# A change to a kernel

A Trainium2 kernel in raw Bass. Each change is traced through the code before it is run; then its result is given, and at the end why.

## The inputs

The reference program's inputs, by name, type and shape:

~~~text
L0_attn_a_x: float32 [2, 1024, 128]
L0_attn_a_time_maa_x: float32 [1, 1, 128]
L0_attn_a_time_maa_w: float32 [1, 1, 128]
L0_attn_a_time_maa_k: float32 [1, 1, 128]
L0_attn_a_time_maa_v: float32 [1, 1, 128]
L0_attn_a_time_maa_r: float32 [1, 1, 128]
L0_attn_a_maa_w1: float32 [128, 128]
L0_attn_a_maa_w2: float32 [4, 32, 128]
L0_attn_a_decay_w1: float32 [128, 64]
L0_attn_a_decay_w2: float32 [64, 128]
L0_attn_a_time_decay: float32 [1, 1, 128]
L0_attn_a_time_faaaa: float32 [1, 16, 1, 1, 8]
L0_attn_a_Wr: float32 [128, 128]
L0_attn_a_Wk: float32 [128, 128]
L0_attn_a_Wv: float32 [128, 128]
L0_attn_a_Wo: float32 [128, 128]
L0_attn_a_ln_g: float32 [128]
L0_attn_a_ln_b: float32 [128]
L0_attn_b_w_qkv: float32 [3072, 128]
L0_attn_b_w_out: float32 [128, 1024]
L0_attn_b_b_out: float32 [128]
L0_ffn_gate_w: float32 [128, 32]
L0_ffn_shared_gate_w: float32 [128, 256]
L0_ffn_shared_up_w: float32 [128, 256]
L0_ffn_shared_down_w: float32 [256, 128]
L0_ffn_routed_gate_w: float32 [32, 128, 256]
L0_ffn_routed_up_w: float32 [32, 128, 256]
L0_ffn_routed_down_w: float32 [32, 256, 128]
~~~

## The kernel

This version passes the check below. Parts that the changes do not touch are left out, as marked.

~~~python
from contextlib import ExitStack
import concourse.bass as bass
from concourse import mybir
F32 = mybir.dt.float32
BF16 = mybir.dt.bfloat16
I32 = mybir.dt.int32
U32 = mybir.dt.uint32
ALU = mybir.AluOpType
ACT = mybir.ActivationFunctionType
AX = mybir.AxisListType.X
P = 128
C = 128
BATCH = 2
SEQ = 1024
TOK = BATCH * SEQ
TILES = TOK // P
CHUNK = 512
CT = CHUNK // P
STEPS = TOK // CHUNK
HALVES = SEQ // CHUNK
EPS = 1e-5
ARENA = 23808
BACK_AT = ARENA - TOK
HEADS_A = 16
N_A = C // HEADS_A
DECAY = 64
MIX = 32
HEADS_B = 16
D_B = 64
PAIRS = HEADS_B * D_B // P
LEVELS = 5
QK = 3 * CHUNK
TILES_B = QK // P
EXPERTS = 32
INNER = 256
WROW = 2 * INNER + INNER // P * C
SLOT_ROWS = 32
SLOTS = 96
SIDE = P // SLOT_ROWS
RUNS = SLOTS * SLOT_ROWS // P
ROW = C + 1
ROUNDER = 2.0 ** 23
assert SLOTS >= TOK // SLOT_ROWS + EXPERTS - 1 and RUNS % 8 == 0
CONST = {}
_at = 0
for _n, _w in [("ident", P), ("head_ones", P), ("later", P), ("expert_rank", EXPERTS),
               ("tile_reset", EXPERTS * TILES), ("slot_no", SLOTS), ("tile_start", TILES),
               ("mask_causal", 32), ("mask_block", 32), ("half", TILES), ("pick", N_A * P)]:
    CONST[_n] = (_at, _w)
    _at += _w
CONST_COLS = _at
class Chain:
    def __init__(self, eng, sem):
        self.eng, self.sem, self.n, self.moving = eng, sem, 0, 0
    def __call__(self, ins):
        ins.then_inc(self.sem, 1)
        self.n += 1
        self.eng.wait_ge(self.sem, self.moving + self.n)
    def enter(self, i, per):
        self.moving, self.start, self.per = i * per, self.n, per
    def leave(self, times):
        assert self.n - self.start == self.per, (self.n - self.start, self.per)
        self.moving, self.n = 0, self.start + self.per * times
def hybrid_block(nc, w, out):
    with ExitStack() as ctx:
        def sb(name, shape, dt=F32):
            return ctx.enter_context(nc.sbuf_tensor(name, shape, dt))
        def sem(name):
            return ctx.enter_context(nc.semaphore(name))
        psum = ctx.enter_context(nc.psum_tensor("psum", [P, 8 * 512], F32))
        bank = [psum[:, i * 512:i * 512 + 512] for i in range(8)]
        experts = sb("experts", [P, EXPERTS * WROW])
        x_tok = sb("x_tok", [P, TOK])
        const = sb("const", [P, CONST["pick"][0]])
        vectors = sb("vectors", [P, 9])
        gate_w = sb("gate_w", [P, EXPERTS])
        shared_up = sb("shared_up", [P, 2 * INNER])
        shared_down = sb("shared_down", [P, INNER // P * C])
        zeros = sb("zeros", [P, C])
        place_col = sb("place_col", [P, 1])
        spare = sb("spare", [P, RUNS])
        exact_bf = sb("exact_bf", [P, 2 * P], BF16)
        ones_bf, later_bf = exact_bf[:, 0:P], exact_bf[:, P:2 * P]
        attend_bf = sb("attend_bf", [P, 2 * P], BF16)
        mask_bf, pair_bf = attend_bf[:, 0:P], attend_bf[:, P:2 * P]
        masks = sem("masks")
        stat = sb("stat", [P, 4 * CT])
        arena = sb("arena", [P, ARENA])
        used = [0]
        def carve(n):
            at = used[0]
            used[0] += n
            assert used[0] <= ARENA, used[0]
            return arena[:, at:at + n]
        def constant(name):
            at, width = CONST[name]
            return const[:, at:at + width]
        ident = constant("ident")
        (maa_x, maa_w, maa_k, maa_v, maa_r, t_decay, faaaa, ln_g, ln_b) = (vectors[:, i:i + 1] for i in range(9))
        sorted_x = [nc.dram_tensor(f"sorted_x{k}", (RUNS * P, ROW), F32, kind="Internal").ap() for k in range(2)]
        y_tok = nc.dram_tensor("y_tok", (TOK + RUNS * P, C), F32, kind="Internal").ap()
        loaded, loaded_later, loaded_turned = sem("loaded"), sem("loaded_later"), sem("loaded_turned")
        loaded_x, loaded_experts = sem("loaded_x"), sem("loaded_experts")
        ids = sem("ids")
        zero_row, zeroed, stored = sem("zero_row"), sem("zeroed"), sem("stored")
        dve_chain, act_chain, pool_chain = sem("dve_chain"), sem("act_chain"), sem("pool_chain")
        ln_var, ln_rstd = sem("ln_var"), sem("ln_rstd")
        def tiles_of(ap):
            return ap.rearrange("p (a b) -> p a b", b=C)
        def over(col):
            return col.unsqueeze(2).to_broadcast([P, CT, C])
        mean, var, rstd = (stat[:, CT * i:CT * i + CT] for i in range(3))
        def norm_first(dve, chain, src, centred, square):
            chain(dve.reduce_sum(mean, src, AX))
            chain(dve.scalar_tensor_tensor(tiles_of(centred), over(mean), -1.0 / C, src, ALU.mult, ALU.add))
            chain(dve.tensor_tensor(square, centred, centred, ALU.mult))
            chain(dve.reduce_sum(var, tiles_of(square), AX))
            dve.tensor_scalar(var, var, 1.0 / C, EPS, ALU.mult, ALU.add).then_inc(ln_var, 1)
        def norm_last(dve, centred, target, n):
            dve.wait_ge(ln_rstd, n + 1)
            return dve.tensor_tensor(tiles_of(target), tiles_of(centred), over(rstd), ALU.mult)
        def norm(dve, chain, src, centred, square, target, n, free):
            norm_first(dve, chain, src, centred, square)
            free()
            return norm_last(dve, centred, target, n)
        def norm_power(pool, n, var=var, rstd=rstd):
            pool.wait_ge(ln_var, n + 1)
            pool.tensor_tensor(rstd, var, constant("half")[:, 0:CT], ALU.pow).then_inc(ln_rstd, 1)
        w1 = carve(4 * MIX)
        w1_now, w1_before = carve(4 * MIX), carve(4 * MIX)
        w2 = carve(C)
        dw1 = carve(DECAY)
        dw2 = carve(C)
        dw2_mean = carve(C)
        wrkvo = carve(4 * C)
        wv_turned, wo_turned = carve(C), carve(C)
        ln_turned = carve(2)
        a_heads, a_spread, a_rows = carve(P), carve(2 * P), carve(2 * P)
        a_decay = carve(1)
        a_bn, a_stats = carve(CT * 6), [[carve(2 * CT) for _ in range(STEPS)] for _ in range(2)]
        a_rstd, a_shift = ([[carve(CT) for _ in range(STEPS)] for _ in range(2)] for _ in range(2))
        a_xn, a_yn = carve(CHUNK), carve(CHUNK)
        F_ROWS_AT, F_SMALL_AT = used[0], ARENA - 400
        a_x = [carve(CHUNK + 1) for _ in range(2)]
        a_xx, a_mix, a_th = carve(CHUNK), carve(CHUNK), carve(CHUNK)
        a_t = [carve(CHUNK) for _ in range(4)]
        F_ROWS_END = used[0]
        a_d = carve(CHUNK)
        a_k, a_v, a_r = ([carve(CHUNK) for _ in range(2)] for _ in range(3))
        a_kv, a_g = [carve(CHUNK) for _ in range(4)], [carve(CHUNK) for _ in range(4)]
        a_state = carve(N_A * (CHUNK + 1)).rearrange("p (m t) -> p m t", m=N_A)
        a_ruk, a_diag, a_y, a_ynt = (carve(CHUNK) for _ in range(4))
        assert used[0] <= F_SMALL_AT, used[0]
        s = {n: sem("a_" + n) for n in (
            "heads weights mixers spread rows_in rows decay_in decay_mean decay_exp var rstd shift var_y rstd_y shift_y xn xt xs xx "
            "mix_in mix wf tw shifted tv hidden th dlog d proj rkv rowed kv state g picked ruk diag_in diag dv dvacc "
            "y yt yn yn_t yn_copied o added").split()}
        XT_BANK, DECAYS, WIDE, YB, OB = bank[0], bank[1], bank[2:6], bank[6], bank[7]
        MIX_BANK = WIDE[3]
        HALF = N_A // 2
        def after(eng, signal, count):
            if count > 0:
                eng.wait_ge(signal, count)
        def turned(columns):
            return columns.rearrange("p (h q j) -> p j q h", q=2, j=4)
# ... lines 166 to 183 left out
            def mix_out(c):
                pe.wait_ge(s["mix"], c + 1)
                after(pe, s["kv"], N_A * (c - 1) + HALF)
                for f in range(4):
                    i = pe.matmul(WIDE[f][:, :], w2[f * MIX:f * MIX + MIX, :], a_mix[f * MIX:f * MIX + MIX, :],
                                  start=True, stop=True)
                i.then_inc(s["wf"], 1)
            def decay_hidden(c):
                pe.wait_ge(s["tw"], 2 * c + 1)
                after(pe, s["decay_exp"], c)
                after(pe, s["diag"], c - 1)
                after(pe, s["added"], c - 2)
                pe.matmul(OB[0:DECAY, :], dw1, a_x[c % 2][:, 1:CHUNK + 1], start=True, stop=False)
                pe.matmul(OB[0:DECAY, :], dw1, a_t[0], start=False, stop=True).then_inc(s["hidden"], 1)
            def decay_out(c):
                pe.wait_ge(s["th"], c + 1)
                pe.matmul(OB[:, :], dw2_mean[0:DECAY, :], a_th[0:DECAY, :], start=True, stop=True).then_inc(s["dlog"], 1)
# ... lines 201 to 232 left out
            def add_diagonal(c):
                pe.wait_ge(s["dv"], c + 1)
                pe.matmul(YB[:, :], ident, a_diag, start=False, stop=False).then_inc(s["dvacc"], 1)
            def diagonal(c):
                pe.wait_ge(s["ruk"], c + 1)
                pe.wait_ge(s["decay_exp"], min(c + 2, STEPS))
                after(pe, s["added"], c - 1)
                pe.matmul(OB[:, :], a_heads, a_ruk, start=True, stop=True).then_inc(s["diag_in"], 1)
            def turn_y(c):
                pe.wait_ge(s["y"], c + 1)
                pe.wait_ge(s["xs"], min(c + 4, STEPS))
                after(pe, s["yn_copied"], c)
                for t in range(CT):
                    i = pe.transpose(XT_BANK[:, t * P:t * P + P], a_y[:, t * P:t * P + P], ident)
                i.then_inc(s["yt"], 1)
            def turn_back(c):
                pe.wait_ge(s["yn"], c + 1)
                for t in range(CT):
                    i = pe.transpose(XT_BANK[:, t * P:t * P + P], a_yn[:, t * C:t * C + C], ident)
                i.then_inc(s["yn_t"], 1)
# ... lines 253 to 278 left out
            def keep_busy(c, n):
                after(pe, s["y"], c)
                for _ in range(n):
                    pe.matmul(YB[:, :], ident, wrkvo, start=True, stop=True)
# ... lines 283 to 334 left out
            def norm_x(c):
                act.wait_ge(s["shift"], c + 1)
                after(act, s["xt"], c)
                for t in range(CT):
                    i = act.activation(a_xn[:, t * C:t * C + C], x_tok[:, c * CHUNK + t * C:c * CHUNK + t * C + C],
                                       ACT.Identity, scale=a_rstd[0][c][:, t:t + 1], bias=a_shift[0][c][:, t:t + 1])
                i.then_inc(s["xn"], 1)
# ... lines 342 to 350 left out
            def mix(c):
                act.wait_ge(s["mix_in"], c + 1)
                after(act, s["wf"], c)
                act.activation(a_mix, MIX_BANK[:, :], ACT.Tanh).then_inc(s["mix"], 1)
            def shift_mixed(c):
                act.wait_ge(s["wf"], c + 1)
                after(act, s["proj"], 3 * c)
                for f in (2, 3):
                    act.activation(a_t[f], WIDE[f][:, :], ACT.Identity, bias=(maa_v, maa_r)[f - 2]).then_inc(s["shifted"], 1)
            def hidden(c):
                act.wait_ge(s["hidden"], c + 1)
                after(act, s["dlog"], c)
                act.activation(a_th[0:DECAY, :], OB[0:DECAY, :], ACT.Tanh).then_inc(s["th"], 1)
            def decay_log(c):
                act.wait_ge(s["dlog"], c + 1)
                after(act, s["d"], c)
                act.activation(a_d, OB[:, :], ACT.Exp, bias=a_decay[:, 0:1]).then_inc(s["decay_exp"], 1)
            def decay(c):
                act.wait_ge(s["decay_exp"], c + 1)
                after(act, s["state"], N_A * c)
                act.activation(DECAYS[:, :], a_d, ACT.Exp, scale=-1.0).then_inc(s["d"], 1)
# ... lines 372 to 382 left out
            def copy_diagonal(c):
                act.wait_ge(s["diag_in"], c + 1)
                after(act, s["dvacc"], c)
                act.activation(a_diag, OB[:, :], ACT.Copy).then_inc(s["diag"], 1)
            def copy_y(c):
                act.wait_ge(s["picked"], 2 * c + 2)
                act.wait_ge(s["dvacc"], c + 1)
                after(act, s["yt"], c)
                act.activation(a_y, YB[:, :], ACT.Copy).then_inc(s["y"], 1)
            def norm_y(c):
                act.wait_ge(s["shift_y"], c + 1)
                after(act, s["yn_t"], c)
                for t in range(CT):
                    i = act.activation(a_yn[:, t * C:t * C + C], XT_BANK[:, t * C:t * C + C],
                                       ACT.Identity, scale=a_rstd[1][c][:, t:t + 1], bias=a_shift[1][c][:, t:t + 1])
                i.then_inc(s["yn"], 1)
# ... lines 399 to 472 left out
            def power(which, c, seen):
                pool.wait_ge(s[("var", "var_y")[which]], seen)
                pool.tensor_tensor(a_rstd[which][c], a_stats[which][c][:, 1:2 * CT:2], constant("half")[:, 0:CT], ALU.pow)\
                    .then_inc(s[("rstd", "rstd_y")[which]], 1)
            def difference(c):
                pool.wait_ge(s["xs"], c + 1)
                after(pool, s["tw"], 2 * c)
                after(pool, s["tv"], 2 * c)
                x = a_x[c % 2]
                pool.tensor_tensor(a_xx, x[:, 0:CHUNK], x[:, 1:CHUNK + 1], ALU.subtract).then_inc(s["xx"], 1)
            def mixed(c, f):
                pool.wait_ge(s["shifted"], 2 * c + f - 1)
                pool.wait_ge(s["xx"], c + 1)
                pool.tensor_tensor(a_t[f], a_t[f], a_xx, ALU.mult).then_inc(s["tv"], 1)
            def products(c):
                pool.wait_ge(s["rkv"], 3 * c + 3)
                after(pool, s["diag_in"], c)
                pool.tensor_tensor(a_ruk, a_r[c % 2], a_k[c % 2], ALU.mult).then_inc(s["ruk"], 1)
            def weigh(c, m):
                pool.wait_ge(s["state"], N_A * c + m + 1)
                after(pool, s["picked"], 2 * c + (m >= HALF))
                pool.tensor_tensor(a_g[m % HALF], a_r[c % 2], a_state[:, m, 0:CHUNK], ALU.mult).then_inc(s["g"], 1)
            def diagonal(c):
                pool.wait_ge(s["diag"], c + 1)
                pool.tensor_tensor(a_diag, a_diag, a_v[c % 2], ALU.mult).then_inc(s["dv"], 1)
# ... lines 498 to 550 left out
            def shift(which, c, seen):
                dve.wait_ge(s[("rstd", "rstd_y")[which]], seen)
                dve.scalar_tensor_tensor(a_shift[which][c], a_stats[which][c][:, 0:2 * CT:2], -1.0, a_rstd[which][c],
                                         ALU.mult, ALU.mult).then_inc(s[("shift", "shift_y")[which]], 1)
            def mixed(c, f):
                dve.wait_ge(s["wf"], c + 1)
                dve.wait_ge(s["xx"], c + 1)
                after(dve, s["proj"], 3 * c)
                dve.scalar_tensor_tensor(a_t[f], WIDE[f][:, :], (maa_w, maa_k)[f], a_xx, ALU.add, ALU.mult)\
                   .then_inc(s["tw"], 1)
# ... lines 561 to 568 left out
            def key_value(c, m):
                if m % HALF == 0:
                    dve.wait_ge(s["rkv"], 3 * c + 2)
                    dve.wait_ge(s["rowed"], 2 * c + m // HALF + 1)
                after(dve, s["state"], N_A * c + m - HALF + 1)
                dve.tensor_tensor(a_kv[m % HALF], a_k[c % 2], WIDE[m % HALF][:, :], ALU.mult).then_inc(s["kv"], 1)
            def scan(c, m):
                if m == 0:
                    dve.wait_ge(s["d"], c + 1)
                dve.wait_ge(s["kv"], N_A * c + m + 1)
                dve.tensor_tensor_scan(a_state[:, m, 1:CHUNK + 1], DECAYS[:, :], a_kv[m % HALF], a_state[:, m, 0:1],
                                       ALU.mult, ALU.add).then_inc(s["state"], 1)
            def add_output(c):
                dve.wait_ge(s["o"], c + 1)
                chunk = x_tok[:, c * CHUNK:c * CHUNK + CHUNK]
                dve.tensor_tensor(chunk, chunk, OB[:, :], ALU.add).then_inc(s["added"], 1)
# ... lines 585 to 643 left out
                if back:
                    shift(1, c - 1, c)
                if now:
                    for m in range(HALF, N_A):
                        scan(c, m)
                if c == STEPS - 1:
                    front_shift(dve, 0, 1)
                if c == STEPS:
                    front_shift(dve, 0, 2)
                    route(dve, chain, 0, 1)
                    add_output(c - 1)
            dve.wait_ge(s["added"], STEPS)
            return chain
        used[0] = 0
        f_gated = [carve(CHUNK) for _ in range(2)]
        f_h = [carve(CHUNK) for _ in range(2)]
        f_upto, f_place = (carve(EXPERTS * TILES) for _ in range(2))
        f_tiles, f_first, f_upto_slot, f_ones, f_slot_cmp = (carve(EXPERTS) for _ in range(5))
        f_slot_col, f_slot_row, f_place_row = carve(1), carve(SLOTS), carve(TILES)
        assert used[0] <= F_ROWS_AT, used[0]
        used[0] = F_ROWS_AT
        f_xs = carve(TILES * ROW).rearrange("p (i c) -> p i c", c=ROW)
        f_xt = carve(TOK)
        assert used[0] <= F_ROWS_END, used[0]
        f_one_hot = sb("one_hot", [P, EXPERTS * TILES], BF16)
        f_slot_at, f_row = sb("slot_at", [P, SLOTS], I32), sb("row", [P, TILES], U32)
        f_to = sb("to", [P, RUNS], U32)
        f_gx = [carve(ROW) for _ in range(8)]
        f_gxt = [carve(P) for _ in range(2)]
        f_sg, f_sh = ([a[:, i * INNER:i * INNER + INNER] for i in range(2)] for a in f_gated)
        f_sht = [f_h[0][:, i * INNER:i * INNER + INNER] for i in range(2)]
        f_gy = [carve(C) for _ in range(4)]
        f_w = [carve(WROW) for _ in range(6)]
        f_w_act, f_w_dve = ([carve(WROW) for _ in range(5)] for _ in range(2))
        assert used[0] <= F_SMALL_AT, used[0]
        used[0] = F_SMALL_AT
        f_bn, f_stats = carve(CT * 6), [carve(2 * CT) for _ in range(STEPS)]
        f_rstd, f_shift = ([carve(CT) for _ in range(STEPS)] for _ in range(2))
        f_best, f_score, f_rank = carve(TILES), carve(TILES), carve(CT)
        f_pick = [carve(CT * EXPERTS) for _ in range(2)]
        f_back = arena[:, BACK_AT:ARENA]
        LN_F, LN_B = [0, 2 * STEPS], STEPS
        signals = ("ids shift xn xt xt_copied logits best scored scaled counts rank placed slot_col slot_row rows shared gated h y_shared down "
                   "gx_t gxt gu sg sh sh_t sht y y_copied to w_act w_dve").split()
        t = {n: sem("f_" + n) for n in signals}
        PER = {n: RUNS for n in signals}
        PER.update({n: STEPS for n in "shift xn xt xt_copied logits best scored scaled y_shared down".split()})
        PER.update({n: 1 for n in "ids counts rank placed slot_col slot_row rows".split()})
        PER.update(shared=4 * STEPS, gated=2 * STEPS, h=2 * STEPS)
        gathered = [sem(f"f_gathered{c}") for c in range(STEPS)]
        scattered, returned = sem("f_scattered"), [sem(f"f_returned{j}") for j in range(4)]
        slot_in, w_slot = [sem(f"f_slot_in{j}") for j in range(8)], [sem(f"f_w_slot{j}") for j in range(6)]
        def front_done(eng, k, name, count):
            if count > 0:
                eng.wait_ge(t[name], PER[name] * k + count)
        def front_bank(c):
            return bank[2 + c % 2]
        def part_of(col, c, width=CT):
            return col[:, c * width:c * width + width]
        def front_statistics(dve, chain, c):
            for i in range(CT):
                ins = dve.bn_stats(f_bn[:, 6 * i:6 * i + 6], x_tok[:, c * CHUNK + i * C:c * CHUNK + i * C + C])
            chain(ins)
            for i in range(CT):
                ins = dve.bn_aggr(f_stats[c][:, 2 * i:2 * i + 2], f_bn[:, 6 * i:6 * i + 6])
            chain(ins)
            var = f_stats[c][:, 1:2 * CT:2]
            dve.tensor_scalar(var, var, EPS, None, ALU.add).then_inc(ln_var, 1)
        def front_power(pool, k, c):
            norm_power(pool, c + LN_F[k], f_stats[c][:, 1:2 * CT:2], f_rstd[c])
        def front_shift(dve, k, c):
            dve.wait_ge(ln_rstd, LN_F[k] + c + 1)
            dve.scalar_tensor_tensor(f_shift[c], f_stats[c][:, 0:2 * CT:2], -1.0, f_rstd[c], ALU.mult, ALU.mult)\
               .then_inc(t["shift"], 1)
        def front_norm(act, k, c):
            front_done(act, k, "shift", c + 1)
            for i in range(CT):
                ins = act.activation(f_xs[:, c * CT + i, 0:C], x_tok[:, c * CHUNK + i * C:c * CHUNK + i * C + C],
                                     ACT.Identity, scale=f_rstd[c][:, i:i + 1], bias=f_shift[c][:, i:i + 1])
            ins.then_inc(t["xn"], 1)
        def front_turn(pe, k, c):
            front_done(pe, k, "xn", c + 1)
            front_done(pe, k, "best", c - 1)
            for i in range(CT):
                mm = pe.transpose(front_bank(c)[:, i * P:i * P + P], f_xs[:, c * CT + i, 0:C], ident)
            mm.then_inc(t["xt"], 1)
        def front_copy(act, k, c):
            front_done(act, k, "xt", c + 1)
            act.activation(f_xt[:, c * CHUNK:c * CHUNK + CHUNK], front_bank(c)[:, :], ACT.Copy).then_inc(t["xt_copied"], 1)
        def front_logits(pe, k, c):
            front_done(pe, k, "xt_copied", c + 1)
            for i in range(CT):
                mm = pe.matmul(front_bank(c)[:, i * EXPERTS:i * EXPERTS + EXPERTS],
                               f_xt[:, c * CHUNK + i * P:c * CHUNK + i * P + P], gate_w[:, :], start=True, stop=True)
            mm.then_inc(t["logits"], 1)
        def route(dve, chain, k, c):
            front_done(dve, k, "logits", c + 1)
            logit = front_bank(c)[:, 0:CT * EXPERTS].rearrange("p (i e) -> p i e", e=EXPERTS)
            best = part_of(f_best, c)
            wide = lambda a: a.unsqueeze(2).to_broadcast([P, CT, EXPERTS])
            is_best, key = (a.rearrange("p (i e) -> p i e", e=EXPERTS) for a in f_pick)
            falling = constant("expert_rank").unsqueeze(1).to_broadcast([P, CT, EXPERTS])
            chain(dve.reduce_max(best, logit, AX))
            chain(dve.tensor_tensor(is_best, logit, wide(best), ALU.is_ge))
            chain(dve.tensor_tensor(key, is_best, falling, ALU.mult))
            chain(dve.reduce_max(f_rank, key, AX))
            dve.tensor_tensor(
                f_one_hot[:, :].rearrange("p (e i) -> p i e", e=EXPERTS)[:, c * CT:c * CT + CT, :],
                falling, wide(f_rank), ALU.is_equal).then_inc(t["best"], 1)
            front_done(dve, k, "best", c + 1)
        def front_score(act, k, c):
            front_done(act, k, "best", c + 1)
            act.activation(part_of(f_score, c), part_of(f_best, c), ACT.Sigmoid).then_inc(t["scored"], 1)
        def front_scale(pool, k, c):
            front_done(pool, k, "xt", c + 1)
            front_done(pool, k, "scored", c + 1)
            rows = f_xs[:, c * CT:c * CT + CT, 0:C]
            pool.tensor_tensor(rows, rows, part_of(f_score, c).unsqueeze(2).to_broadcast([P, CT, C]), ALU.mult)\
                .then_inc(t["scaled"], 1)
        def row_ids(dve):
            dve.tensor_scalar(f_xs[:, :, C], constant("tile_start"), place_col[:, 0:1], None, ALU.add).then_inc(t["ids"], 1)
        def f_pe(pe, k):
            def done(eng, name, count):
                if count > 0:
                    eng.wait_ge(t[name], PER[name] * k + count)
            if k == 0:
                front_turn(pe, k, 2)
                front_logits(pe, k, 2)
            else:
                front_turn(pe, k, 0)
                front_turn(pe, k, 1)
                front_logits(pe, k, 0)
                front_logits(pe, k, 1)
                front_turn(pe, k, 2)
                front_logits(pe, k, 2)
            front_turn(pe, k, 3)
            front_logits(pe, k, 3)
            done(pe, "best", STEPS)
            pe.wait_ge(zero_row, 2)
            pe.matmul(bank[1][:, :], ones_bf, f_one_hot[:, :], start=True, stop=True).then_inc(t["counts"], 1)
            pe.matmul(bank[0][:, :], later_bf, f_one_hot[:, :], start=True, stop=True).then_inc(t["rank"], 1)
            def shared_in(c):
                done(pe, "h", 2 * c)
                for n in (0, 2, 1, 3):
                    pe.matmul(bank[2 + n][:, :], shared_up[:, n * P:n * P + P], f_xt[:, c * CHUNK:c * CHUNK + CHUNK],
                              start=True, stop=True).then_inc(t["shared"], 1)
            def shared_out(c):
                done(pe, "h", 2 * c + 2)
                done(pe, "down", c)
                for i in range(CT):
                    for half in range(2):
                        mm = pe.matmul(bank[6][:, i * C:i * C + C], f_h[half][:, i * P:i * P + P],
                                       shared_down[:, half * C:half * C + C], start=(half == 0), stop=(half == 1))
                mm.then_inc(t["y_shared"], 1)
            for c in range(STEPS):
                shared_in(c)
                if c == 0:
                    done(pe, "slot_col", 1)
                    pe.matmul(bank[7][0:1, 0:P], f_slot_col, ident, start=True, stop=True).then_inc(t["slot_row"], 1)
                shared_out(c)
            done(pe, "placed", 1)
            done(pe, "down", STEPS)
            done(pe, "rows", 1)
            pe.wait_ge(loaded_experts, 16 * EXPERT_LOADS)
            expert_at = {}
            def find(s):
                expert_at[s] = pe.value_load(f_slot_at[0:1, SIDE * s:SIDE * s + 1], min_val=0, max_val=(EXPERTS - 1) * WROW)
            def side_weights(s, at, n):
                return (experts[:, bass.ds(expert_at[s] + at, n)], f_w_act[s % 5][:, at:at + n],
                        f_w_dve[s % 5][:, at:at + n], f_w[s % 6][:, at:at + n])
            def turn_in(s):
                pe.wait_ge(slot_in[s % 8], 16 * (RUNS // 8 * k + s // 8 + 1))
                pe.transpose(bank[s % 2][:, 0:P], f_gx[s % 8][:, 0:C], ident).then_inc(t["gx_t"], 1)
            def gate_up(s):
                done(pe, "gxt", s + 1)
                done(pe, "w_act", s + 1)
                done(pe, "w_dve", s + 1)
                pe.wait_ge(w_slot[s % 6], 16 * (RUNS // 6 * k + s // 6 + 1))
                for j, weights in enumerate(side_weights(s, 0, 2 * INNER)):
                    rows = slice(SLOT_ROWS * j, SLOT_ROWS * j + SLOT_ROWS)
                    mm = pe.matmul(bank[2 + s % 2][rows, :], f_gxt[s % 2][:, rows], weights, start=True, stop=True)
                mm.then_inc(t["gu"], 1)
            def turn_h(s):
                done(pe, "sh", s + 1)
                for half in range(2):
                    part = slice(half * P, half * P + P)
                    mm = pe.transpose(bank[4 + s % 2][:, part], f_sh[s % 2][:, part], ident)
                mm.then_inc(t["sh_t"], 1)
            def down(s):
                done(pe, "sht", s + 1)
                done(pe, "y_copied", s - 1)
                for half in range(2):
                    for j, weights in enumerate(side_weights(s, 2 * INNER + half * C, C)):
                        rows = slice(half * P + SLOT_ROWS * j, half * P + SLOT_ROWS * j + SLOT_ROWS)
                        mm = pe.matmul(bank[6 + s % 2][SLOT_ROWS * j:SLOT_ROWS * j + SLOT_ROWS, 0:C], f_sht[s % 2][:, rows],
                                       weights, start=(half == 0), stop=(half == 1))
                mm.then_inc(t["y"], 1)
            for s in range(-1, RUNS + 2):
                if 0 <= s < RUNS:
                    find(s)
                if s + 1 < RUNS:
                    turn_in(s + 1)
                if 0 <= s < RUNS:
                    gate_up(s)
                if 0 <= s - 2:
                    down(s - 2)
                if 0 <= s - 1 < RUNS:
                    turn_h(s - 1)
        def f_act(act, k):
            def done(eng, name, count):
                if count > 0:
                    eng.wait_ge(t[name], PER[name] * k + count)
            if k == 0:
                front_norm(act, k, 2)
                front_copy(act, k, 2)
                front_score(act, k, 0)
                front_score(act, k, 1)
                front_norm(act, k, 3)
            else:
                front_norm(act, k, 0)
                front_norm(act, k, 1)
                front_copy(act, k, 0)
                front_norm(act, k, 2)
                front_copy(act, k, 1)
                front_norm(act, k, 3)
                front_score(act, k, 0)
                front_copy(act, k, 2)
                front_score(act, k, 1)
            front_copy(act, k, 3)
            front_score(act, k, 2)
            front_score(act, k, 3)
            for c in range(STEPS):
                for n in range(2):
                    done(act, "shared", 4 * c + 2 * n + 1)
                    done(act, "h", 2 * (c - 1) + n + 1)
                    act.activation(f_gated[n], bank[2 + n][:, :], ACT.Silu).then_inc(t["gated"], 1)
            def copy_in(s):
                done(act, "gx_t", s + 1)
                done(act, "gu", s - 1)
                act.activation(f_gxt[s % 2], bank[s % 2][:, 0:P], ACT.Copy).then_inc(t["gxt"], 1)
            def gate(s):
                done(act, "gu", s + 1)
                done(act, "sh", s - 1)
                act.activation(f_sg[s % 2], bank[2 + s % 2][:, 0:INNER], ACT.Silu).then_inc(t["sg"], 1)
            def copy_y(s):
                done(act, "y", s + 1)
                after(act, returned[s % 4], 16 * (RUNS // 4 * k + s // 4))
                act.activation(f_gy[s % 4], bank[6 + s % 2][:, 0:C], ACT.Copy).then_inc(t["y_copied"], 1)
            def copy_weights(s):
                done(act, "y", s - 4)
                at = act.value_load(f_slot_at[0:1, SIDE * s + 1:SIDE * s + 2], min_val=0, max_val=(EXPERTS - 1) * WROW)
                act.activation(f_w_act[s % 5], experts[:, bass.ds(at, WROW)], ACT.Copy).then_inc(t["w_act"], 1)
# ... lines 896 to 902 left out
                if 0 <= s and s + 2 < RUNS:
                    copy_weights(s + 2)
                if 0 <= s < RUNS:
                    gate(s)
                if 0 <= s - 2:
                    copy_y(s - 2)
        def f_dve(dve, chain, k):
            def done(eng, name, count):
                if count > 0:
                    eng.wait_ge(t[name], PER[name] * k + count)
            if k == 0:
                front_statistics(dve, chain, 3)
                route(dve, chain, k, 2)
                front_shift(dve, k, 3)
            else:
                front_statistics(dve, chain, 0)
                front_statistics(dve, chain, 1)
                front_shift(dve, k, 0)
                front_statistics(dve, chain, 2)
                front_shift(dve, k, 1)
                row_ids(dve)
                front_statistics(dve, chain, 3)
                front_shift(dve, k, 2)
                route(dve, chain, k, 0)
                front_shift(dve, k, 3)
                route(dve, chain, k, 1)
                route(dve, chain, k, 2)
            chain(dve.memset(f_ones, 1.0))
            route(dve, chain, k, 3)
            by = lambda a: a.rearrange("p (e i) -> p e i", e=EXPERTS)
            spread = lambda a: a.unsqueeze(2).to_broadcast([P, EXPERTS, TILES])
            done(dve, "counts", 1)
            chain(dve.tensor_tensor_scan(f_upto, constant("tile_reset"), bank[1][:, :], 0.0, ALU.mult, ALU.add))
            chain(dve.tensor_scalar(f_tiles, by(f_upto)[:, :, TILES - 1], SLOT_ROWS / 2 - 0.5, 1.0 / SLOT_ROWS,
                                    ALU.add, ALU.mult))
            chain(dve.tensor_scalar(f_tiles, f_tiles, ROUNDER, None, ALU.add))
            chain(dve.tensor_scalar(f_tiles, f_tiles, ROUNDER, None, ALU.subtract))
            chain(dve.tensor_tensor_scan(f_upto_slot, f_ones, f_tiles, 0.0, ALU.mult, ALU.add))
            chain(dve.tensor_tensor(f_first, f_upto_slot, f_tiles, ALU.subtract))
            chain(dve.tensor_scalar(f_first, f_first, float(SLOT_ROWS), None, ALU.mult))
            done(dve, "rank", 1)
            chain(dve.tensor_tensor(f_place, f_upto, bank[0][:, :], ALU.add))
            chain(dve.tensor_tensor(by(f_place), by(f_place), spread(f_first), ALU.add))
            chain(dve.tensor_tensor(f_place, f_place, f_one_hot[:, :], ALU.mult))
            chain(dve.reduce_sum(f_place_row, f_place.rearrange("p (e i) -> p i e", e=EXPERTS), AX))
            dve.tensor_copy(f_row[:, :], f_place_row).then_inc(t["placed"], 1)
            def product_shared(c):
                done(dve, "y_shared", c)
                for n in range(2):
                    done(dve, "shared", 4 * c + 2 * n + 2)
                    done(dve, "gated", 2 * c + n + 1)
                    dve.tensor_tensor(f_h[n], f_gated[n], bank[4 + n][:, :], ALU.mult).then_inc(t["h"], 1)
            def add_shared(c):
                chunk = x_tok[:, c * CHUNK:c * CHUNK + CHUNK]
                done(dve, "y_shared", c + 1)
                dve.tensor_tensor(chunk, chunk, bank[6][:, :], ALU.add).then_inc(t["down"], 1)
            chain(dve.tensor_scalar(f_slot_cmp, f_upto_slot, place_col[:, 0:1], None, ALU.is_le))
            chain(dve.reduce_sum(f_slot_col, f_slot_cmp, AX))
            dve.tensor_scalar(f_slot_col, f_slot_col, EXPERTS - 1.0, None, ALU.min).then_inc(t["slot_col"], 1)
            product_shared(0)
            done(dve, "slot_row", 1)
            chain(dve.tensor_scalar(f_slot_row[0:1, :], bank[7][0:1, 0:SLOTS], float(WROW), None, ALU.mult))
            dve.tensor_copy(f_slot_at[0:1, :], f_slot_row[0:1, :]).then_inc(t["rows"], 1)
            for c in range(STEPS):
                add_shared(c)
                if c + 1 < STEPS:
                    product_shared(c + 1)
            def product(s):
                done(dve, "sg", s + 1)
                done(dve, "sh_t", s - 1)
                dve.tensor_tensor(f_sh[s % 2], f_sg[s % 2], bank[2 + s % 2][:, INNER:2 * INNER], ALU.mult)\
                   .then_inc(t["sh"], 1)
            def copy_h(s):
                done(dve, "sh_t", s + 1)
                done(dve, "y", s - 1)
                dve.tensor_copy(f_sht[s % 2], bank[4 + s % 2][:, 0:INNER]).then_inc(t["sht"], 1)
            def copy_weights(s):
                done(dve, "y", s - 4)
                at = dve.value_load(f_slot_at[0:1, SIDE * s + 2:SIDE * s + 3], min_val=0, max_val=(EXPERTS - 1) * WROW)
                dve.tensor_copy(f_w_dve[s % 5], experts[:, bass.ds(at, WROW)]).then_inc(t["w_dve"], 1)
            done(dve, "rows", 1)
            dve.wait_ge(loaded_experts, 16 * EXPERT_LOADS)
            for s in range(2):
                copy_weights(s)
            for s in range(0, RUNS + 1):
                if s >= 1:
                    copy_h(s - 1)
                if s < RUNS:
                    product(s)
                if s + 2 < RUNS:
                    copy_weights(s + 2)
            done(dve, "down", STEPS)
        def add_experts(dve, k, c):
            dve.wait_ge(gathered[c], 16 * (k + 1))
            part = slice(c * CHUNK, c * CHUNK + CHUNK)
            return dve.tensor_tensor(x_tok[:, part], x_tok[:, part], f_back[:, part], ALU.add)
        def f_pool(pool, k):
            def done(eng, name, count):
                if count > 0:
                    eng.wait_ge(t[name], PER[name] * k + count)
            if k == 0:
                front_scale(pool, k, 0)
                front_scale(pool, k, 1)
                front_power(pool, k, 3)
            else:
                for c in range(STEPS):
                    front_power(pool, k, c)
                front_scale(pool, k, 0)
                front_scale(pool, k, 1)
            front_scale(pool, k, 2)
            front_scale(pool, k, 3)
            done(pool, "scaled", STEPS)
            done(pool, "ids", 1)
            done(pool, "placed", 1)
            pool.wait_ge(zeroed, 64)
            for i in range(TILES):
                pool.indirect_dma_start(out=sorted_x[k], out_offset=bass.IndirectOffsetOnAxis(ap=f_row[:, i:i + 1], axis=0),
                                        in_=f_xs[:, i, :], in_offset=None).then_inc(scattered, 16)
            def address(s):
                pool.wait_ge(slot_in[s % 8], 16 * (RUNS // 8 * k + s // 8 + 1))
                pool.tensor_copy(f_to[:, s:s + 1], f_gx[s % 8][:, C:ROW]).then_inc(t["to"], 1)
            for s in range(2):
                address(s)
            for s in range(RUNS):
                if s + 2 < RUNS:
                    address(s + 2)
                done(pool, "to", s + 1)
                done(pool, "y_copied", s + 1)
                pool.indirect_dma_start(out=y_tok, out_offset=bass.IndirectOffsetOnAxis(ap=f_to[:, s:s + 1], axis=0),
                                        in_=f_gy[s % 4], in_offset=None).then_inc(returned[s % 4], 16)
        def f_sp(sp, k):
            def done(eng, name, count):
                if count > 0:
                    eng.wait_ge(t[name], PER[name] * k + count)
            def weights(s):
                done(sp, "y", s - 5)
                at = sp.value_load(f_slot_at[0:1, SIDE * s + 3:SIDE * s + 4], min_val=0, max_val=(EXPERTS - 1) * WROW)
                sp.dma_start(f_w[s % 6], w["experts"][:, bass.ds(at, WROW)]).then_inc(w_slot[s % 6], 16)
            def fetch(s):
                done(sp, "gx_t", s - 7)
                done(sp, "to", s - 7)
                sp.dma_start(f_gx[s % 8], sorted_x[k][s * P:s * P + P, :]).then_inc(slot_in[s % 8], 16)
            done(sp, "rows", 1)
            for s in range(6):
                if s % 2 == 0:
                    done(sp, "down", s // 2)
                weights(s)
            sp.wait_ge(scattered, 16 * TILES * (k + 1))
            for s in range(8):
                fetch(s)
            for s in range(6, RUNS):
                if s + 2 < RUNS:
                    fetch(s + 2)
                weights(s)
            for j in range(4):
                sp.wait_ge(returned[j], 16 * (RUNS // 4) * (k + 1))
            for c in range(STEPS):
                sp.dma_start(tiles_of(f_back[:, c * CHUNK:c * CHUNK + CHUNK]),
                             y_tok[c * CHUNK:c * CHUNK + CHUNK].rearrange("(i p) c -> p i c", p=P)).then_inc(gathered[c], 16)
        used[0] = 0
        b_x = carve(TOK)
        b_odd, b_even = carve(TOK // 2), carve(TOK // 2)
        b_q, b_k = carve(QK), carve(QK)
        b_v = [carve(TILES_B * P).rearrange("p (i d) -> p i d", d=P) for _ in range(2)]
        b_s = carve(QK)
        b_max = carve(2 * TILES_B)
        b_e = [carve(QK) for _ in range(2)]
        b_y, b_zt, b_rec, b_yn = carve(SEQ), carve(SEQ), carve(SEQ), carve(SEQ)
        b_rz = carve(SEQ // 32)
        b_w, b_wo = [carve(3 * P) for _ in range(2)], [carve(C) for _ in range(2)]
        b_bias = carve(C)
        b_ones = carve(D_B)
        b_bn, b_stats = carve(CT * 6), [carve(2 * CT) for _ in range(STEPS)]
        b_rstd, b_shift = ([carve(CT) for _ in range(STEPS)] for _ in range(2))
        assert used[0] <= BACK_AT, used[0]
        b_norm = [b_y[:, 0:CHUNK], b_y[:, CHUNK:SEQ]] + [carve(CHUNK) for _ in range(2)]
        assert used[0] <= BACK_AT, used[0]
        b_warm = carve(1)
        coarse_of = [[b_rec[:, 0:SEQ // 2], b_yn], [carve(SEQ // 2), carve(SEQ // 2)]]
        assert used[0] <= F_SMALL_AT, used[0]
        b_pool = [[], []]
        for b in range(BATCH):
            at = 0
            for level in range(1, LEVELS + 1):
                width = SEQ // 2 ** level
                b_pool[b].append(coarse_of[b][0] if level == 1 else coarse_of[b][1][:, at:at + width])
                at += 0 if level == 1 else width
        h = {n: sem("b_" + n) for n in (
            "shift xn xt x pooled packed packed_odd ready coarse proj drained scored subbed turned expd weighed merged summed y_out z_out divided normed o biased "
            "acc").split()}
        w_in, wo_in, bias_in = [sem(f"b_w_in{r}") for r in range(2)], [sem(f"b_wo_in{r}") for r in range(2)], sem("b_bias_in")
        UNITS = BATCH * PAIRS
        IN, IN_Y = 8, (2, 3)
        MERGES = LEVELS
        filled = []
        for n in range(-1, UNITS + 1):
            if n + 1 < UNITS:
                filled += [("in", n + 1, j) for j in range(IN) if j not in IN_Y]
            if n in (2, 3):
                filled += [("turn", n, 0)]
            if n >= 1:
                filled += [("out", n - 1, j) for j in range(2)]
        turn_of = {f: i for i, f in enumerate(filled)}
        def ring(kind, n, j):
            if kind == "in" and j in IN_Y:
                return Y[j - IN_Y[0]]
            return bank[turn_of[kind, n, j] % 2]
        S, Y, Z = bank[2:4], bank[4:6], bank[6:8]
        def turned_in(c):
            return Z[c] if c < 2 else ring("turn", c, 0)
        scores_of = psum[:, 2 * 512:4 * 512].rearrange("p (h i k) -> p h i k", h=2, k=D_B)
        FINE, ROUGH = slice(0, 8), slice(8, TILES_B)
        def chunk_of(a, part):
            a = a[:, 0:2 * CHUNK] if part == FINE else a[:, 2 * CHUNK:QK]
            return a.rearrange("p (h i k) -> p h i k", h=2, k=D_B)
        def qk_block(a, i, r):
            return a[:, i * P + r * 64:i * P + r * 64 + 64]
        def half_columns(a, c):
            b, r = c // HALVES, c % HALVES
            return a[:, b * SEQ:b * SEQ + SEQ].rearrange("p (i r k) -> p i r k", r=2, k=64)[:, :, r, :]
        def rough_columns(a):
            return a.rearrange("p (b i r k) -> p b i r k", b=2, i=4, r=2)
        def packed(level, side, dst, b):
            half = b_pool[b][level - 1].rearrange("p (r c) -> p r c", r=2)
            dst = rough_columns(dst)[:, b]
            if level == 1:
                pairs = half.rearrange("p r (i g two k) -> p r i g two k", i=2, two=2, k=16)
                dst = dst[:, 0:2].rearrange("p i r (g k) -> p i r g k", k=16)
                return [(dst[:, :, r], pairs[:, r, :, :, side]) for r in range(2)]
            if level < 4:
                pairs = half.rearrange("p r (g two k) -> p r g two k", two=2, k=16)
                to = dst[:, level, :, 0:64] if level == 2 else dst[:, 3, :, 0:32]
                return [(to.rearrange("p r (g k) -> p r g k", k=16), pairs[:, :, :, side])]
            if level == 4:
                return [(dst[:, 3, :, 32:48], half[:, :, 16 * side:16 * side + 16])]
            return [(dst[:, 3, 1, 48:64], half[:, side, :])]
        def pooled_up_to(level, b):
            return (LEVELS + 1) * b + level + 1
        def places(r, i):
            if i < 8:
                return [(slice(0, 64), lambda a: a[:, 64 * i:64 * i + 64])]
            if i < 11:
                span, first = (2, 4 * (i - 8)) if i < 10 else (4, 0)
                return [(slice(0, 64), lambda a: a.rearrange("p (g c s) -> p g c s", c=32, s=span)
                         [:, first:first + 4, 16:32, span - 1])]
            found = [(slice(0, 32), lambda a: a.rearrange("p (g c s) -> p g c s", c=32, s=8)[:, :, 16:32, 7]),
                     (slice(32, 48), lambda a: a[:, 256 + 15:512:16])]
            if r == 1:
                found.append((slice(48, 64), lambda a: a[:, 31:512:32]))
            return found
        def merged_columns(a):
            fine = a[:, 0:2 * CHUNK].rearrange("p (h t) -> p h t", h=2)
            rough = a[:, 2 * CHUNK:QK].rearrange("p (h i k) -> p h i k", h=2, k=D_B)
            one = rough[:, :, 0:2].rearrange("p h i (g s) -> p h (i g) s", s=16)
            two = rough[:, :, 2].rearrange("p h (g s) -> p h g s", s=16)
            three = rough[:, :, 3, 0:32].rearrange("p h (g s) -> p h g s", s=16)
            return [(fine.rearrange("p h (g c s) -> p h g c s", c=32, s=2)[:, :, :, 16:32, 1], one),
                    (fine.rearrange("p h (g c s) -> p h g c s", c=32, s=4)[:, :, :, 16:32, 3], two),
                    (fine.rearrange("p h (g c s) -> p h g c s", c=32, s=8)[:, :, :, 16:32, 7], three),
                    (fine[:, :, 256 + 15:512:16], rough[:, :, 3, 32:48]),
                    (fine[64:128, :, 31:512:32], rough[64:128, :, 3, 48:64])]
        def last_place(r, i, cols):
            return i == TILES_B - 1 and cols.stop == (48, 64)[r]
# ... lines 1166 to 1173 left out
            def keep_busy(times):
                for _ in range(times):
                    pe.matmul(Y[0], ident, const[:, 0:CHUNK], start=True, stop=True)
# ... lines 1177 to 1316 left out
        def b_act(act):
            def norm_x(c):
                act.wait_ge(h["shift"], c - 1)
                for t in range(CT):
                    i = act.activation(b_norm[c][:, t * C:t * C + C], x_tok[:, c * CHUNK + t * C:c * CHUNK + t * C + C],
                                       ACT.Identity, scale=b_rstd[c][:, t:t + 1], bias=b_shift[c][:, t:t + 1])
                i.then_inc(h["xn"], 1)
            def copy_x(c):
                act.wait_ge(h["xt"], c + 1)
                act.activation(half_columns(b_x, c), turned_in(c).rearrange("p (i k) -> p i k", k=64), ACT.Copy)\
                   .then_inc(h["x"], 1)
            def pack(b):
                for level in range(1, LEVELS + 1):
                    act.wait_ge(h["pooled"], pooled_up_to(level, b))
                    for to, part in packed(level, 1, b_odd, b):
                        i = act.activation(to, part, ACT.Copy, scale=0.25 ** level)
                i.then_inc(h["packed_odd"], 1)
            def drain(n, j):
# ... lines 1335 to 1360 left out
            def copy_y(n):
                act.wait_ge(h["weighed"], 2 * n + 2)
                after(act, h["normed"], 2 * n)
                act.activation(b_y, psum[:, 4 * 512:6 * 512], ACT.Copy).then_inc(h["y_out"], 1)
# ... lines 1365 to 1392 left out
        def b_dve(dve, chain):
# ... lines 1394 to 1403 left out
            def norm_x(c):
                dve.wait_ge(ln_rstd, LN_B + c + 1)
                for t in range(CT):
                    i = dve.tensor_scalar(b_norm[c][:, t * C:t * C + C], x_tok[:, c * CHUNK + t * C:c * CHUNK + t * C + C],
                                          b_stats[c][:, 2 * t:2 * t + 1], b_rstd[c][:, t:t + 1], ALU.subtract, ALU.mult)
                i.then_inc(h["xn"], 1)
            def shift(c):
                dve.wait_ge(ln_rstd, LN_B + c + 1)
                dve.scalar_tensor_tensor(b_shift[c], b_stats[c][:, 0:2 * CT:2], -1.0, b_rstd[c], ALU.mult, ALU.mult)\
                   .then_inc(h["shift"], 1)
            def pool_first(c):
                dve.wait_ge(h["x"], c + 1)
                two = half_columns(b_x, c).rearrange("p i (n two) -> p i n two", two=2)
                to = b_pool[c // HALVES][0].rearrange("p (r i n) -> p r i n", r=2, i=8)[:, c % HALVES]
                dve.tensor_tensor(to, two[:, :, :, 0], two[:, :, :, 1], ALU.add).then_inc(h["pooled"], 1)
            def pool_rest(b):
                for level in range(2, LEVELS + 1):
                    dve.wait_ge(h["pooled"], pooled_up_to(level - 1, b))
                    two = b_pool[b][level - 2].rearrange("p (n two) -> p n two", two=2)
                    dve.tensor_tensor(b_pool[b][level - 1], two[:, :, 0], two[:, :, 1], ALU.add).then_inc(h["pooled"], 1)
# ... lines 1424 to 1504 left out
        def b_pool_engine(pool):
# ... lines 1506 to 1512 left out
            def power(c):
                norm_power(pool, c + LN_B, b_stats[c][:, 1:2 * CT:2], b_rstd[c])
            def pack(b):
                for level in range(1, LEVELS + 1):
                    pool.wait_ge(h["pooled"], pooled_up_to(level, b))
                    for to, part in packed(level, 0, b_even, b):
                        i = pool.tensor_copy(to, part)
                i.then_inc(h["packed"], 1)
            def pool_first(c):
                pool.wait_ge(h["x"], c + 1)
                two = half_columns(b_x, c).rearrange("p i (n two) -> p i n two", two=2)
                to = b_pool[c // HALVES][0].rearrange("p (r i n) -> p r i n", r=2, i=8)[:, c % HALVES]
                pool.tensor_tensor(to, two[:, :, :, 0], two[:, :, :, 1], ALU.add).then_inc(h["pooled"], 1)
            def pool_rest(b):
                for level in range(2, LEVELS + 1):
                    pool.wait_ge(h["pooled"], pooled_up_to(level - 1, b))
                    two = b_pool[b][level - 2].rearrange("p (n two) -> p n two", two=2)
                    pool.tensor_tensor(b_pool[b][level - 1], two[:, :, 0], two[:, :, 1], ALU.add).then_inc(h["pooled"], 1)
            def add_bias(b):
                pool.wait_ge(h["xn"], HALVES * (b + 1))
                pool.wait_ge(bias_in, 16)
                x3 = x_tok[:, b * SEQ:b * SEQ + SEQ].rearrange("p (i c) -> p i c", c=C)
                pool.tensor_tensor(x3, x3, b_bias.unsqueeze(1).to_broadcast([P, TILES // BATCH, C]), ALU.add)\
                    .then_inc(h["biased"], 1)
# ... lines 1537 to 1569 left out
            def weights_in(n):
                sp.dma_start(b_w[n % 2].rearrange("p (n c) -> p n c", c=P), w["w_qkv"][n % PAIRS])\
                  .then_inc(w_in[n % 2], 16)
            def out_weights_in(n):
                sp.dma_start(b_wo[n % 2], w["w_out"][n % PAIRS]).then_inc(wo_in[n % 2], 16)
# ... lines 1575 to 1598 left out
        LOADS, LATER_LOADS, TURNED_LOADS = len(loads), len(later), len(turned_loads)
        EXPERT_LOADS = 8
        @block.sync
        def _(sp):
# ... lines 1603 to 1614 left out
            for k in range(2):
                empty = sorted_x[k].rearrange("(s p) c -> p s c", p=P)
                sp.dma_start(empty[:, :, 0:C], zeros[:, :].unsqueeze(1).to_broadcast([P, RUNS, C])).then_inc(zeroed, 16)
                sp.wait_ge(zeroed, 32 * k + 16)
# ... lines 1619 to 1628 left out
        def _(pe):
            a_pe(pe)
            f_pe(pe, 0)
            b_pe(pe)
            f_pe(pe, 1)
# ... lines 1634 to 1662 left out
        def _(dve):
            chain = a_dve(dve)
            f_dve(dve, chain, 0)
            b_dve(dve, chain)
            f_dve(dve, chain, 1)
            for c in range(STEPS):
                add_experts(dve, 1, c).then_inc(final, 1)
# ... lines 1670 to 1672 left out
    def put(name, value):
        at, width = CONST[name]
        c[:, at:at + width] = np.broadcast_to(value, (P, width))
# ... lines 1676 to 1692 left out
def kernel(**inputs):
# ... lines 1694 to 1723 left out
    for name, v in laid.items():
        v = np.ascontiguousarray(v)
        arrays["in_" + name] = v
        aps[name] = nc.dram_tensor("in_" + name, v.shape, mybir.dt.from_np(v.dtype), kind="ExternalInput").ap()
    out = nc.dram_tensor("out_0", (TILES, P, C), F32, kind="ExternalOutput").ap()
# ... lines 1729 to 1732 left out
~~~

## The check

Each version is built for the chip and then run in the instruction-level simulator with its race detector on. The run must end, and the outputs must be finite and agree with the reference within bounds. A version can fail by a data race, a semaphore race, a deadlock, NaN or inf, wrong values, a read of memory that it has not written, or a refusal by the build. The simulator fills memory that was never written with NaN and refuses most reads of bytes that still belong to an earlier tile. The race detector takes semaphore waits and drains, with what follows from them, as order. Queue order serves between TensorE's matmuls and transposes, except in the row-tile case below; on another engine it does not order a compute instruction's write after an earlier compute instruction's read, whatever the distance. It also counts as data races, when nothing orders them, two engines on one PSUM bank and 32-partition quadrant, reads included; two matmuls from different row tiles of one tiling mode into one bank and quadrant; and two Pool instructions in which different Q7 cores both read or both write the same 16 partitions, the cores being counted from each operand's start partition. A wait on an engine's compute instruction covers its earlier compute instructions. Most reads of SBUF or PSUM bytes last written under another tensor's name are refused, padding included.

## Change 1, to the kernel above

~~~diff
--- before.py
+++ after.py
@@ -38,7 +38,7 @@
 SLOTS = 96
 SIDE = P // SLOT_ROWS
 RUNS = SLOTS * SLOT_ROWS // P
-ROW = C + 1
+ROW = C + 16
 ROUNDER = 2.0 ** 23
 assert SLOTS >= TOK // SLOT_ROWS + EXPERTS - 1 and RUNS % 8 == 0
 CONST = {}
@@ -761,6 +761,7 @@
             pool.tensor_tensor(rows, rows, part_of(f_score, c).unsqueeze(2).to_broadcast([P, CT, C]), ALU.mult)\
                 .then_inc(t["scaled"], 1)
         def row_ids(dve):
+            dve.memset(f_xs[:, :, C + 1:ROW], 0.0)
             dve.tensor_scalar(f_xs[:, :, C], constant("tile_start"), place_col[:, 0:1], None, ALU.add).then_inc(t["ids"], 1)
         def f_pe(pe, k):
             def done(eng, name, count):
@@ -1020,7 +1021,7 @@
                                         in_=f_xs[:, i, :], in_offset=None).then_inc(scattered, 16)
             def address(s):
                 pool.wait_ge(slot_in[s % 8], 16 * (RUNS // 8 * k + s // 8 + 1))
-                pool.tensor_copy(f_to[:, s:s + 1], f_gx[s % 8][:, C:ROW]).then_inc(t["to"], 1)
+                pool.tensor_copy(f_to[:, s:s + 1], f_gx[s % 8][:, C:C + 1]).then_inc(t["to"], 1)
             for s in range(2):
                 address(s)
             for s in range(RUNS):
@@ -1041,7 +1042,7 @@
             def fetch(s):
                 done(sp, "gx_t", s - 7)
                 done(sp, "to", s - 7)
-                sp.dma_start(f_gx[s % 8], sorted_x[k][s * P:s * P + P, :]).then_inc(slot_in[s % 8], 16)
+                sp.dma_start(f_gx[s % 8][:, 0:C + 1], sorted_x[k][s * P:s * P + P, 0:C + 1]).then_inc(slot_in[s % 8], 16)
             done(sp, "rows", 1)
             for s in range(6):
                 if s % 2 == 0:
~~~

### Trace

1. The diff, hunk by hunk.
   - `ROW` goes from 129 to 144. It sizes `f_xs`, `f_gx` and the `sorted_x` rows, and shifts the carves from `f_xt` to `f_w_dve`.
   - `row_ids` gains a DVE `memset` of `f_xs[:, :, 129:144]`.
   - `address` reads column `C:C + 1` of `f_gx`.
   - `fetch` moves only columns 0:129. No PSUM bank or semaphore count changes.

2. Does the space hold? `F_ROWS_AT` = 128+256+128+64+128+128+512+256+2+128+256+256+1+24+64+64+1024 = 3419. The rows region holds 1026+1536+2048 = 4610, ending at 8029. `f_xs` is 2304 and `f_xt` 2048, so the end is 7771 ≤ 8029. Next come `f_gx` 1152 (8923), `f_gxt` 256 (9179), `f_gy` 512 (9691), `f_w` 4608 (14299), `f_w_act` 3840 (18139) and `f_w_dve` 3840 (21979). The limit is 23408, so 1429 floats (5716 bytes) remain. The asserts hold.

3. `BACK_AT` is 23808-2048 = 21760. The old end was 21619; the new one is 21979, so `f_w_dve[4]` (21211..21979) now overlaps `f_back` by 219 columns. Can the gather overwrite weights still being read? SP issues it only after `returned[j]` reaches 96*(k+1) for all four j. Each return follows `y_copied`, which follows `y`, and those increments come from the `down` matmuls that read the slot. All 24 runs are finished by then.

4. The opposite direction: in pass 1 `copy_weights(4)` writes over bytes that `add_experts` of pass 0 read. The pass-1 routing and `rows` waits depend on `x_tok` updated from those reads, through the attention block's chains. The write is ordered by semaphores, not by the DVE queue. At pass 1's end the gather again sits behind `returned`.

5. Front work overlaps stage A's tail, so which old buffers do the new addresses hit? The A buffers are `a_x` 3419/3932, `a_xx` 4445, `a_mix` 4957, `a_th` 5469 and `a_t` 5981, 6493, 7005, 7517.
   - `f_xs` chunk 0 is 3419..3995, where old was ..3935: both meet the two `a_x`.
   - Chunk 1, 3995..4571 against old 3935..4451: `a_x[1]` and `a_xx` in both.
   - Chunk 2, 4571..5147 against 4451..4967: `a_xx` and `a_mix`.
   - Chunk 3, 5147..5723 against 4967..5483: `a_mix` and `a_th`.
   - `f_xt` chunks start at 5723, 6235, 6747, 7259 against 5483, 5995, 6507, 7019. Each meets the same pair as before, chunk 0 being `a_th`, `a_t[0]`.

   No A buffer is met newly by a chunk, so waits that cover whole buffers still cover them.

6. `row_ids` of pass 0 is called in a left-out part of `a_dve`. Its id column spans `a_x` to `a_th`, formerly ending at 5482 and now at 5707, both in `a_th`; the pads lie beside it in the same buffers. The memset precedes the existing write under the same waits.

7. Who writes the pads before the scatter reads `f_xs[:, i, :]`, for i = 0, 8 and 15? The memset covers columns 129..143 of all 16 tiles. Pool waits for `ids`, incremented by the next DVE instruction, and the check counts a wait on an engine's compute instruction as covering its earlier compute instructions. `front_norm` and `front_scale` stop at column 128, so nothing races on the pads. Pass 1 calls `row_ids` again, after stage B reused those bytes.

8. Pass 1 now lets `f_xs` reach `b_k` (5632..7168), where the old end was 5483. `row_ids` stands after `front_statistics` and `front_shift`, on finished attention output; the score matmuls reading `b_k` come earlier in that dependence. `f_xt` already lay there.

9. Does `fetch` read unwritten DRAM? For s = 0, 12 and 23 it takes 0:129. Columns 0:128 are zeroed; column 128 of unused slots depends on the left-out second clearing DMA (`zeroed` reaches 64 with four DMAs). Its exact slice is hidden, and no mismatch can be asserted. Source and destination are both [128,129], and unfilled pads of a row are never read. The turn reads 0:C and `address` reads one column, both landed under `slot_in`.

10. Operands: a DVE fp32 memset of a [128,16,15] SBUF view is plain, and the scatter rows are 144 on both sides, into rows of 144. The widened fetch slots are still released by `gx_t` and `to`.

11. Stage-B buffers prefetched into the moved weight slots: SP's loads follow its `returned` waits. `b_ones` (20152) moves from slot 3 to slot 2, whose last user is run 22 instead of 23, which is earlier. Other early writes are in left-out lines.

12. The riskiest new access is `f_w_dve[4]` sharing bytes with `f_back`, closed by `sp.wait_ge(returned[j], ...)`. Next is the pad read, closed by `done(pool, "ids", 1)`. The printed lines show no failure, so the forecast is a pass, with the hidden clearing DMA as residual doubt.

Verdict before the run: it passes the check (chance of passing: 84 in 100).

### Result

The version passed the check. It also gave the right result on a Trainium2 chip.

## Why change 1 passed

A near version read memory that it had not written, or went out of bounds:

~~~text
RuntimeError: Attempt to read data for sbuf tensor arena (id: 19) accessed memory that's partially uninitialized
~~~

From that version to this one:

~~~diff
--- before.py
+++ after.py
@@ -762,4 +762,5 @@
                 .then_inc(t["scaled"], 1)
         def row_ids(dve):
+            dve.memset(f_xs[:, :, C + 1:ROW], 0.0)
             dve.tensor_scalar(f_xs[:, :, C], constant("tile_start"), place_col[:, 0:1], None, ALU.add).then_inc(t["ids"], 1)
         def f_pe(pe, k):
~~~

The weak place is the pad that `ROW = C + 16` adds. The scatter sends `in_=f_xs[:, i, :]`, now 144 columns per tile, while `front_norm` and `front_scale` stop at column 128 and the id write fills only column 128. Columns 129 to 143 have one writer, `dve.memset(f_xs[:, :, C + 1:ROW], 0.0)`. It sits before the DVE instruction that raises `ids`, and Pool waits with `done(pool, "ids", 1)`; by the check's rule that wait covers the earlier memset.

The near version differs only by that memset and stops with "sbuf tensor arena ... partially uninitialized". The message names no instruction; the scatter of `f_xs` is the likely reader. The code suggests why only part is unwritten: `a_th` occupies columns 5469 to 5980, and its printed write is `a_th[0:DECAY, :]`, partitions 0 to 63. The pads of tiles 14 and 15 start at 5564 and 5708, inside it, so partitions 64 to 127 there likely held nothing. Pads over fully written stage A buffers would hold old finite data. The rule, a refusal to read unwritten memory, comes from the check and the message.

The trace in hindsight. Step 7 decided it: it asked who writes columns 129 to 143 before the scatter and closed on the memset and the `ids` wait. It did not note that the printed write of `a_th` covers 64 partitions only, which is likely why the memset is necessary. The sums recount: `f_xs` ends at 5723, the weight slots at 21979, slack 1429 floats, overlap with `f_back` 219. Steps 4, 5, 6, 8, 9 and 11 rested partly on left-out lines. The pass settles for the checker the doubts on the second clearing DMA, the moved stage A and B overlaps and the `f_back` overlap. Step 12 ranked that overlap above the pad; the near run shows the pad was the live risk.

To carry over. When a row is widened and a transfer still sends whole rows, find the writer of the new columns on every partition before the first send, and the wait that orders it. An earlier user of the same bytes may have written only some partitions.
